# A change to a kernel

A Trainium2 kernel in raw Bass. Each change is traced through the code before it is run; then its result is given, and at the end why.

## The inputs

From the reference program:

~~~python
kernel_name = 'mk_cond_seq_d2_seqx_r4_4ecc62'
~~~

The reference program's inputs, by name, type and shape:

~~~text
x: float32 [16, 256, 256]
cond_1024: float32 [16, 256]
mask_BxS_bf1: bool [16, 256]
L0_cond_w_proj: float32 [512, 256]
L0_cond_b_proj: float32 [512]
L0_cond_rms_weight: float32 [256]
L1_cond_wq: float32 [256, 256]
L1_cond_bq: float32 [256]
L1_cond_wk: float32 [256, 256]
L1_cond_bk: float32 [256]
L1_cond_wv: float32 [256, 256]
L1_cond_bv: float32 [256]
L1_cond_wo: float32 [256, 256]
L1_cond_bo: float32 [256]
L1_cond_ln1_g: float32 [256]
L1_cond_ln1_b: float32 [256]
L1_cond_ada1_w: float32 [256, 512]
L1_cond_ada1_b: float32 [512]
L1_cond_ln2_g: float32 [256]
L1_cond_ln2_b: float32 [256]
L1_cond_ada2_w: float32 [256, 512]
L1_cond_ada2_b: float32 [512]
L1_cond_ff_w1: float32 [256, 1024]
L1_cond_ff_b1: float32 [1024]
L1_cond_ff_w2: float32 [1024, 256]
L1_cond_ff_b2: float32 [256]
~~~

## The kernel

This version passes the check below. Parts that the changes do not touch are left out, as marked.

~~~python
from contextlib import ExitStack
import numpy as np
import concourse.bass as bass
from concourse import mybir
F32 = mybir.dt.float32
F32R = mybir.dt.float32r
U8 = mybir.dt.uint8
ACT = mybir.ActivationFunctionType
ALU = mybir.AluOpType
AX = mybir.AxisListType
P = 128
NB, SEQ, D = 16, 256, 256
NH, HD = 16, 16
FF = 1024
NT = SEQ // P
KD = D // P
MF = FF // P
PAIRS = NH // 2
QUADS = NH // 4
STK = 64
VW = 32
EPS_RMS, EPS_LN, EPS_Q = 1e-6, 1e-5, 1e-5
ROUND = 1.5 * 2.0 ** 23
MASKED = 1e30
V_G, V_B, V_ADA, V_BV, V_F1, V_SPLIT, V_SEL = 0, 4, 8, 16, 18, 26, 27
V_ONE = V_SEL + NB
V_N = V_ONE + 1
R_QK, R_O, R_F, R_N = 0, 2 * D, 3 * D, 4 * D
SETUP_COND = 10
SETUP_WSUM = SETUP_COND + 1
SETUP_WQ = SETUP_WSUM + 2 * KD + 7
SETUP_EMB = SETUP_WQ + 4
SETUP_AFF = SETUP_EMB + 4
SETUP_ALL = SETUP_AFF + 6
PE_CT, PE_SUM, PE_EMB, PE_ADA, PE_BIAS = 1, 2, 3, 4, 5
def build(nc, x_in, cond, cond_t, mask, wproj_t, rows48, vecs, bias_row, rope, ident_in,
          wqkv_in, wo_in, ada1_in, ada2_in, w1_in, w2_in, out):
    with ExitStack() as ctx:
        def sb(name, shape, dt=F32):
            return ctx.enter_context(nc.sbuf_tensor(name, shape, dt))
        def pb(name, shape):
            return ctx.enter_context(nc.psum_tensor(name, shape, F32))
        def sem(name):
            return ctx.enter_context(nc.semaphore(name))
        X = sb("X", [P, NB * NT, D])
        wqkv = sb("wqkv", [P, 2, KD, 3 * D], F32R)
        wo = sb("wo", [P, 2, KD, D], F32R)
        w2 = sb("w2", [P, 2, MF, D], F32R)
        w1_raw = sb("w1_raw", [P, KD, FF])
        vec = sb("vec", [P, V_N])
        rope_sb = sb("rope_sb", [P, 2, NT, HD])
        ident = sb("ident", [P, P])
# ... lines 53 to 61 left out
        cqT = sb("cqT", [P, KD, 48])
        w_st = sb("w_st", [P, 4])
        r16 = sb("r16", [48, 3 * D])
        emb_r = sb("emb_r", [48, 2 * D], F32R)
        sel_b = sb("sel_b", [48, P], F32R)
        aff = sb("aff", [P, 2, 2 * KD, NB])
        aff_s = sb("aff_s", [P, 2, 2 * KD, NB])
        ss = sb("ss", [P, NT])
        ss2 = sb("ss2", [P, NT])
        rin = sb("rin", [P, NT])
        sq_junk = sb("sq_junk", [P, NT, D])
        bn = sb("bn", [P, NT, 6])
        mv = sb("mv", [P, NT, 2])
        var2 = sb("var2", [P, NT])
        rstd = sb("rstd", [P, NT])
        neg_half = sb("neg_half", [P, NT])
        eps_rms = sb("eps_rms", [P, NT])
        eps_ln = sb("eps_ln", [P, NT])
        wait_pad = sb("wait_pad", [P, 1])
        xh = sb("xh", [P, NT, D])
        hf = sb("hf", [P, KD, SEQ])
        hT = sb("hT", [P, 2, 2, KD, SEQ], F32R)
        rot = sb("rot", [P, NT, 2, 2 * D])
        qk = sb("qk", [P, NT, 2 * D])
        tok = sb("tok", [P, NT, 2, NH, STK], F32R)
        qst = sb("qst", [P, 2, PAIRS, SEQ], F32R)
        kst = sb("kst", [P, 2, PAIRS, SEQ], F32R)
        val = sb("val", [P, 2, NT, NH, VW])
        nmax = sb("nmax", [P, 2, NT, P])
        mrow = sb("mrow", [P, SEQ], F32R)
        prob = sb("prob", [P, 2, 4, NT, SEQ])
# ... lines 93 to 95 left out
        on = sb("on", [P, KD, SEQ])
# ... lines 97 to 99 left out
        mixed = nc.dram_tensor("mixed", (2, QUADS, P, SEQ), F32, kind="Internal").ap()
        rsums = nc.dram_tensor("rsums", (2, NH, SEQ), F32, kind="Internal").ap()
        prob_flat = prob[:].rearrange("p u h t n -> p (u h t n)")
        wp, wpq = (prob_flat[:, u * KD * 2 * D:(u + 1) * KD * 2 * D].rearrange("p (k n) -> p k n", k=KD) for u in range(2))
        ada_sb = [prob_flat[:, u * KD * 2 * D:(u + 1) * KD * 2 * D].rearrange("p (k n) -> p k n", k=KD) for u in (2, 3)]
        c16, cq16 = on[0:NB, 0, :], on[0:NB, 1, :]
        bv_cols = onf[:].rearrange("p k n -> p (k n)")[:, 0:KD * P].rearrange("p (k n) -> p k n", k=KD)
        emb, emb_h = xh[0:48].rearrange("p t n -> p (t n)"), onT[0:48, 0].rearrange("p k n -> p (k n)")
# ... lines 108 to 110 left out
        wqkv_raw = rot_flat[:, 0:KD * 3 * D].rearrange("p (k n) -> p k n", k=KD)
        wo_raw = rot_flat[:, KD * 3 * D:KD * 4 * D].rearrange("p (k n) -> p k n", k=KD)
        w2_raw = oT[:].rearrange("p u g n -> p (u g n)").rearrange("p (m n) -> p m n", m=MF)
        w1 = tok[:].rearrange("p t a h s -> p (t a h s)").rearrange("p (a k n) -> p a k n", a=2, k=KD)
        g_f = [src.rearrange("p (u m n) -> p u m n", u=2, m=2)[:, u] for src in (
            qk[:].rearrange("p t n -> p (t n)"), rot_flat[:, 2 * NT * D:4 * NT * D]) for u in range(2)]
        g_h, g_l = qst, kst
        yout = rot_flat[:, 0:2 * NT * D].rearrange("p (u t n) -> p u t n", u=2, t=NT)
        s1 = pb("s1", [P, 2, NT, SEQ])
        s2 = pb("s2", [P, 2, NT, SEQ])
        po = pb("po", [P, 2 * SEQ])
        mb = [pb(f"mb{i}", [P, 512]) for i in range(3)]
        ld = {k: sem("ld_" + k) for k in ("wp", "c16", "ident", "ada", "small", "wqkv", "w2", "w1")}
        x_loaded = [sem("x_loaded0"), sem("x_loaded1")]
        zeroed = sem("zeroed")
        dve_setup = sem("dve_setup")
        act_setup = sem("act_setup")
        pool_setup = sem("pool_setup")
        bias_ready, bo_added, b2_added = sem("bias_ready"), sem("bo_added"), sem("b2_added")
        pe_setup = sem("pe_setup")
        squared, rin_s, rin_ready, scaled, x1_ready = (sem(n) for n in ("squared", "rin_s", "rin_ready", "scaled", "x1_ready"))
        bn_s, mv_ready, rstd_s, rstd_ready, xh_ready = (sem(n) for n in ("bn_s", "mv_ready", "rstd_s", "rstd_ready", "xh_ready"))
        sel_ready, ab_done = sem("sel_ready"), sem("ab_done")
        xt_done, h_f, h_hi, hT_ready = (sem(n) for n in ("xt_done", "h_f", "h_hi", "hT_ready"))
        qk_done, rotated, summed, hi_ready, tok_ready = (sem(n) for n in ("qk_done", "rotated", "summed", "hi_ready", "tok_ready"))
        tq_done = [sem("tq_done0"), sem("tq_done1")]
        stk_ready = [sem("stk_ready0"), sem("stk_ready1")]
# ... lines 138 to 150 left out
        def ff_bank(m):
            return (s1, s2)[m // 4][:, m // 2 % 2, m % 2, :]
        def wait(eng, s, value):
            if not isinstance(value, int) or value > 0:
                eng.wait_ge(s, value)
        def pipeline(eng, iteration):
            for b in range(-3, 2):
                iteration(b, b % 2, b // 2)
            with eng.Fori(0, (NB - 5) // 2) as i:
                for u in range(2):
                    iteration(i * 2 + (2 + u), u, i + 1)
            for b in range(2 + (NB - 5) // 2 * 2, NB):
                iteration(b, b % 2, b // 2)
        def live(b):
            return not isinstance(b, int) or 0 <= b < NB
        def first(b):
            return isinstance(b, int) and b == -3
        def last(b):
            return isinstance(b, int) and b == NB - 1
        def feed_forward(eng, iteration):
            for n in range(1, 4):
                iteration(n, n % 2, n // 2)
            with eng.Fori(0, (NB - 5) // 2) as i:
                for u in range(2):
                    iteration(i * 2 + (4 + u), u, i + 2)
            for n in range(4 + (NB - 5) // 2 * 2, NB + 1):
                iteration(n, n % 2, n // 2)
        block = ctx.enter_context(nc.Block())
        def by(s, per, n):
            return lambda batch: (s, batch * per + n)
        USES = [(0, 1, by(stk_ready[1], 4, 1)), (1, 1, by(stk_ready[1], 4, 2)),
# ... lines 182 to 192 left out
        def bank(k):
            return mb[USES[k][0]]
        def bank_free(eng, b, k):
            m = USES[k][0]
            while True:
                b, k = (b, k - 1) if k else (b - 1, len(USES) - 1)
                if isinstance(b, int) and b < -3:
                    return
                if USES[k][0] == m and live(b + USES[k][1]):
                    break
            s, value = USES[k][2](b + USES[k][1])
            wait(eng, s, value)
        @block.sync
        def _(sp):
            sp.dma_start(c16, cond).then_inc(ld["c16"], 16)
            sp.dma_start(wp, wproj_t.rearrange("(k p) n -> p k n", p=P)).then_inc(ld["wp"], 16)
            sp.dma_start(ident[:], ident_in).then_inc(ld["ident"], 16)
            sp.dma_start(condT[:], cond_t.rearrange("(k p) n -> p k n", p=P)).then_inc(ld["ada"], 16)
            for n, a in enumerate((ada1_in, ada2_in)):
                sp.dma_start(ada_sb[n], a.rearrange("(k p) n -> p k n", p=P)).then_inc(ld["ada"], 16)
            sp.dma_start(r16[:], rows48).then_inc(ld["small"], 16)
            sp.dma_start(vec[:], vecs).then_inc(ld["small"], 16)
            sp.dma_start(rope_sb[:], rope).then_inc(ld["small"], 16)
            sp.dma_start(mask_u8[:], mask).then_inc(ld["small"], 16)
            sp.wait_ge(zeroed, 1)
            sp.dma_start(brow[0:1, :], bias_row).then_inc(ld["small"], 16)
            sp.dma_start(brow[32:33, :], bias_row).then_inc(ld["small"], 16)
            def load_x(b, par):
                sp.dma_start(X[:, bass.ds(b * NT, NT), :],
                             x_in[bass.ds(b * SEQ, SEQ), :].rearrange("(t p) n -> p t n", p=P)).then_inc(x_loaded[par], 16)
            load_x(0, 0)
            sp.dma_start(wqkv_raw, wqkv_in.rearrange("(k p) n -> p k n", p=P)).then_inc(ld["wqkv"], 16)
            load_x(1, 1)
            sp.dma_start(wo_raw, wo_in.rearrange("(k p) n -> p k n", p=P)).then_inc(ld["wqkv"], 16)
            sp.dma_start(w2_raw, w2_in.rearrange("(m p) n -> p m n", p=P)).then_inc(ld["w2"], 16)
            for b in (2, 3):
                sp.wait_ge(x_loaded[b % 2], 16)
                load_x(b, b % 2)
            sp.dma_start(w1_raw[:], w1_in.rearrange("(k p) n -> p k n", p=P)).then_inc(ld["w1"], 16)
            def maxima_to_stacks(par, u):
                for j in range(2):
                    sp.dma_start(qst[STK * j:STK * j + 1, par, 4 * u:4 * u + 4, :].bitcast(F32),
                                 mrow[32 * u + 4 * j:32 * u + 4 * j + 4, :].bitcast(F32)).then_inc(max_in[u], 16)
            def put_mixed(n, par, c):
                if live(n):
                    wait(sp, ot_ready, 4 * n + 2 * c + 2)
                    sp.dma_start(mixed[par, 2 * c:2 * c + 2].rearrange("g p n -> p g n"),
                                 oT[:, par, 2 * c:2 * c + 2, :]).then_inc(mix_put[c], 16)
                    for g in (2 * c, 2 * c + 1):
                        sp.dma_start(sums[32 * g:32 * g + 32, :], oT[HD:P:VW, par, g, :]).then_inc(sums_in, 16)
            def get_mixed(n, par, c):
                if live(n):
                    wait(sp, mix_put[c], 16 * (n + 1))
                    wait(sp, on_f, n)
                    rows = mixed[par, 2 * c:2 * c + 2].rearrange("g (j r) n -> (g j) r n", r=VW)
                    sp.dma_start(on[:, c, :], rows[:, 0:HD, :]).then_inc(mix_in[c], 16)
            def put_rsum(n, par):
                if live(n):
                    wait(sp, rsum_ready, n + 1)
                    sp.dma_start(rsums[par].rearrange("h (k n) -> (h k) n", k=8), rsum[:]).then_inc(rsum_put, 16)
            def get_rsum(n, par):
                if live(n):
                    wait(sp, rsum_put, 16 * (n + 1))
                    for c in range(KD):
                        rows = rsums[par, 8 * c:8 * c + 8].rearrange("h (o n) -> h o n", o=1)
                        sp.dma_start(rbc[:, c, :], rows.to_broadcast([8, HD, SEQ])).then_inc(rsum_in, 16)
            def iteration(b, par, hb):
                put_mixed(b - 1, 1 - par, 1)
# ... lines 261 to 279 left out
            def store(n, par, hn):
                if live(n - 1):
                    wait(sp, y_ready, n)
                    sp.dma_start(out[bass.ds((n - 1) * SEQ, SEQ), :].rearrange("(t p) n -> p t n", p=P),
                                 yout[:, 1 - par]).then_inc(stored[1 - par], 16)
            feed_forward(sp, store)
            for s in stored:
                sp.wait_ge(s, 16 * NB // 2)
        @block.gpsimd
        def _(pool):
            g = nc.gpsimd
            g.memset(brow, 0.0).then_inc(zeroed, 1)
            g.memset(cqT[:], 0.0).then_inc(zeroed, 1)
            g.memset(all_ones[:], 1.0).then_inc(zeroed, 1)
            g.memset(neg_half[:], -0.5).then_inc(zeroed, 1)
            g.memset(eps_rms[:], EPS_RMS).then_inc(zeroed, 1)
            g.memset(eps_ln[:], EPS_LN).then_inc(zeroed, 1)
            g.memset(nmax[:], 0.0).then_inc(zeroed, 1)
            g.memset(tok[:].bitcast(F32), 0.0).then_inc(zeroed, 1)
            g.memset(val[:], 0.0).then_inc(zeroed, 1)
            pool.wait_ge(zeroed, 9)
            g.memset(tok[:, :, 0, :, 1:2].bitcast(F32), 1.0).then_inc(zeroed, 1)
            g.memset(tok[:, :, 1, :, 0:1].bitcast(F32), 1.0).then_inc(zeroed, 1)
            pool.wait_ge(zeroed, 11)
            def on_lower(n):
                if live(n):
                    wait(pool, on_hi, n + 1)
                    g.tensor_tensor(onT[:, 1], onf[:], onT[:, 0].bitcast(F32), ALU.subtract).then_inc(ont_ready, 1)
            def iteration(b, par, hb):
                f, s, l = b + 2, b + 1, b + 3
                def inverse_rms():
                    if live(l):
                        wait(pool, squared, l + 1)
                        g.tensor_tensor(ss2[:], ss[:], eps_rms[:], ALU.add).then_inc(rin_s, 1)
                        wait(pool, rin_s, l + 1)
                        wait(pool, scaled, l)
                        g.tensor_tensor(rin[:], ss2[:], neg_half[:, 0:NT], ALU.pow).then_inc(rin_ready, 1)
                if live(l):
                    wait(pool, ab_done, l)
                    g.tensor_copy(sel_b[:], vec[0:48, bass.ds(l + V_SEL, 1)].to_broadcast([48, P])).then_inc(sel_ready, 1)
                if first(b):
                    inverse_rms()
                if live(f):
                    wait(pool, h_hi, f + 1)
                    g.tensor_tensor(hT[:, par, 1], hf[:], hT[:, par, 0].bitcast(F32), ALU.subtract).then_inc(hT_ready, 1)
                def add_bo():
                    if live(f):
                        if isinstance(f, int) and f == 0:
                            pool.wait_ge(bias_ready, 1)
                        wait(pool, xh_ready, f + 1)
                        x1 = X[:, bass.ds(f * NT, NT), :]
                        g.tensor_tensor(x1, x1, bias_sb[:, 0:1, :].to_broadcast([P, NT, D]), ALU.add).then_inc(bo_added, 1)
                early = isinstance(b, int) and b < 0
                if not early:
                    add_bo()
                if not first(b):
                    inverse_rms()
                def add(t):
                    if live(f):
                        wait(pool, rotated, 2 * f + t + 1)
                        wait(pool, hi_ready, 2 * (f - 1) + t + 1)
                        g.tensor_tensor(qk[:, t, :], rot[:, t, 0, :], rot[:, t, 1, :], ALU.add).then_inc(summed, 1)
                if live(s):
                    wait(pool, pv_done, 4 * b)
                    for t in range(NT):
                        m = g.tensor_copy(val[:, 1 - par, t, :, HD:HD + 1],
                                          mask_f[:, bass.ds(s, 1), t:t + 1].to_broadcast([P, NH, 1]))
                    m.then_inc(vmask_ready, 1)
                add(0)
                add(1)
                if first(b):
                    for n, (w, raw) in enumerate(((wqkv[:], wqkv_raw), (wo[:], wo_raw), (w2[:], w2_raw))):
                        pool.wait_ge(act_setup, n + 1)
                        g.tensor_tensor(w[:, 1], raw, w[:, 0].bitcast(F32), ALU.subtract).then_inc(pool_setup, 1)
                def lower(t):
                    if live(f):
                        wait(pool, hi_ready, 2 * f + t + 1)
                        slots = tok[:, t].rearrange("p a h (s e) -> p a h s e", e=HD)
                        src = qk[:, t, :].rearrange("p (a h e) -> p a h e", a=2, e=HD)
                        g.tensor_tensor(slots[:, 0, :, 3, :], src[:, 0], slots[:, 0, :, 1, :].bitcast(F32), ALU.subtract)
                        g.tensor_tensor(slots[:, 1, :, 2, :], src[:, 1], slots[:, 1, :, 1, :].bitcast(F32), ALU.subtract)
                        g.tensor_copy(slots[:, 1, :, 0, 1:2],
                                      mask_b[:, bass.ds(f, 1), t:t + 1].to_broadcast([P, NH, 1])).then_inc(tok_ready, 1)
                lower(0)
                lower(1)
                if live(l):
                    wait(pool, mv_ready, l + 1)
                    g.tensor_tensor(var2[:], mv[:, :, 1], eps_ln[:], ALU.add).then_inc(rstd_s, 1)
                    wait(pool, rstd_s, l + 1)
                    wait(pool, xh_ready, l)
                    g.tensor_tensor(rstd[:], var2[:], neg_half[:], ALU.pow).then_inc(rstd_ready, 1)
                if early:
                    add_bo()
                if last(b):
                    rstd2(0)
                    pool.wait_ge(act_setup, 4)
                    g.tensor_tensor(w1[:, 1], w1_raw[:], w1[:, 0].bitcast(F32), ALU.subtract).then_inc(pool_setup, 1)
                    h2_lower(0, 0)
                on_lower(b - 1)
                if last(b):
                    rstd2(1)
            pool.wait_ge(ld["small"], 16 * 6)
            def rstd2(n):
                if live(n):
                    wait(pool, mv2_ready, n + 1)
                    g.tensor_tensor(var2[:], mv[:, :, 1], eps_ln[:], ALU.add).then_inc(rstd2_s, 1)
                    wait(pool, rstd2_s, n + 1)
                    wait(pool, xh2_ready, n)
                    g.tensor_tensor(rstd[:], var2[:], neg_half[:], ALU.pow).then_inc(rstd2_ready, 1)
            def h2_lower(n, par):
                if live(n):
                    wait(pool, h2_hi, n + 1)
                    g.tensor_tensor(hT[:, par, 1], hf[:], hT[:, par, 0].bitcast(F32), ALU.subtract).then_inc(h2T_ready, 1)
            def g_lower(n, par, i):
                if live(n):
                    wait(pool, g_hi, 4 * n + i + 1)
                    m = slice(2 * i, 2 * i + 2)
                    g.tensor_tensor(g_l[:, par, m, :], g_f[i], g_h[:, par, m, :].bitcast(F32), ALU.subtract).then_inc(g_ready, 1)
            def add_b2(n):
                if live(n):
                    wait(pool, xh2_ready, n + 1)
                    x2 = X[:, bass.ds(n * NT, NT), :]
                    g.tensor_tensor(x2, x2, bias_sb[:, 1:2, :].to_broadcast([P, NT, D]), ALU.add).then_inc(b2_added, 1)
            def ff_iteration(n, par, hn):
                rstd2(n + 1)
                g_lower(n, par, 0)
                g_lower(n, par, 1)
                h2_lower(n + 1, 1 - par)
                g_lower(n, par, 2)
                add_b2(n - 1)
                g_lower(n, par, 3)
# ... lines 411 to 419 left out
        def _(act):
            def exp(b, p):
                if live(b):
                    wait(act, s2_done, 8 * b + p + 1)
                    if p % 2 == 0:
                        wait(act, pv_done, 4 * b + p // 2 - 1)
                    nc.scalar.activation(prob[:, (p // 2) % 2, 2 * (p % 2):2 * (p % 2) + 2].rearrange("p j t n -> p (j t n)"),
                                         s2[:].rearrange("p j t n -> p (j t n)"), ACT.Exp,
                                         scale=1.0 / float(np.sqrt(HD))).then_inc(exped, 1)
            def mix_out(b, par, g):
                if live(b):
                    wait(act, pv_done, 4 * b + g + 1)
                    if g == 0:
                        for put in mix_put:
                            wait(act, put, 16 * (b - 1))
                        wait(act, sums_in, 16 * QUADS * (b - 1))
                    nc.scalar.copy(oT[:, par, g, :], po[:, 0:SEQ]).then_inc(ot_ready, 1)
            def stack(n, par, u, w):
                if live(n):
                    t, keys = w // 2, w % 2
                    src = bank((U_STK0, U_STK1)[u][w])[:].rearrange("p (i n) -> p i n", i=4)
                    wait(act, tq_done[u], 4 * n + w + 1)
                    wait(act, s2_done, 8 * (n - 2) + 4 * (u + 1))
                    nc.scalar.copy((qst, kst)[keys][:, par, 4 * u:4 * u + 4, t * P:(t + 1) * P], src).then_inc(stk_ready[u], 1)
            def hi(f, t):
                if live(f):
                    wait(act, summed, 2 * f + t + 1)
                    wait(act, tq_done[1], 4 * (f - 1) + 2 * t + 2)
                    slots = tok[:, t].rearrange("p a h (s e) -> p a h s e", e=HD)
                    src = qk[:, t, :].rearrange("p (a h o e) -> p a h o e", a=2, o=1, e=HD)
                    nc.scalar.copy(slots[:, 0, :, 1:3, :], src[:, 0].to_broadcast([P, NH, 2, HD]))
                    nc.scalar.copy(slots[:, 1, :, 1:4:2, :],
                                   src[:, 1].to_broadcast([P, NH, 2, HD])).then_inc(hi_ready, 1)
            def affine2(n, src):
                if live(n):
                    wait(act, xt2_done, n + 1)
                    wait(act, h2T_ready, n)
                    for k in range(KD):
                        a = nc.scalar.activation(hf[:, k, :], src[:, k * SEQ:(k + 1) * SEQ], ACT.Identity,
                                                 bias=aff[:, 1, KD + k, bass.ds(n, 1)], scale=aff[:, 0, KD + k, bass.ds(n, 1)])
                    a.then_inc(h2_f, 1)
            def gelu(n, i):
                if live(n):
                    wait(act, f1_done, 4 * n + i + 1)
                    wait(act, g_ready, 4 * (n - 1) + i + 1)
                    for u in range(2):
                        m = 2 * i + u
                        a = nc.scalar.activation(g_f[i][:, u, :], ff_bank(m), ACT.Gelu, bias=vec[:, V_F1 + m:V_F1 + m + 1])
                    a.then_inc(gelued, 1)
            def ff_iteration(n, par, hn):
                gelu(n, 0)
                gelu(n, 1)
                affine2(n + 1, mb[1])
                gelu(n, 2)
                gelu(n, 3)
            def iteration(b, par, hb):
                f, s, l = b + 2, b + 1, b + 3
                if isinstance(b, int) and b == 0:
                    act.wait_ge(pool_setup, 3)
                exp(b, 0)
                mix_out(b - 1, 1 - par, 3)
                stack(s, 1 - par, 1, 0)
                stack(s, 1 - par, 1, 1)
                exp(b, 1)
                stack(s, 1 - par, 1, 2)
                stack(s, 1 - par, 1, 3)
                if live(l):
                    wait(act, x_loaded[1 - par], (hb + 2 + par) * 16)
                    wait(act, rin_ready, l)
                    for t in range(NT):
                        q = nc.scalar.activation(sq_junk[:, t, :], X[:, bass.ds(l * NT + t, 1), :].rearrange("p o n -> p (o n)"),
                                                 ACT.Square, scale=1.0 / float(np.sqrt(D)), accum_out=ss[:, t:t + 1])
                    q.then_inc(squared, 1)
                if first(b):
                    act.wait_ge(ld["wqkv"], 32)
                    nc.scalar.copy(wqkv[:, 0], wqkv_raw).then_inc(act_setup, 1)
                    nc.scalar.copy(wo[:, 0], wo_raw).then_inc(act_setup, 1)
                    act.wait_ge(ld["w2"], 16)
                    nc.scalar.copy(w2[:, 0], w2_raw).then_inc(act_setup, 1)
                    act.wait_ge(dve_setup, SETUP_AFF)
                exp(b, 2)
                if last(b):
                    affine2(0, x2_bank0)
                exp(b, 3)
                mix_out(b, par, 0)
                hi(f, 0)
                exp(b, 4)
                hi(f, 1)
                exp(b, 5)
                mix_out(b, par, 1)
                stack(f, par, 0, 0)
                stack(f, par, 0, 1)
# ... lines 512 to 516 left out
                if last(b + 1):
                    act.wait_ge(ld["w1"], 16)
                    act.wait_ge(tq_done[1], 4 * NB)
                    nc.scalar.copy(w1[:, 0], w1_raw[:]).then_inc(act_setup, 1)
                if last(b):
                    act.wait_ge(summed, 2 * NB)
                    act.wait_ge(tok_ready, 2 * NB)
                if live(l):
                    wait(act, xt_done, l + 1)
                    wait(act, hT_ready, l)
                    for k in range(KD):
                        a = nc.scalar.activation(hf[:, k, :], bank(U_XT)[:, k * SEQ:(k + 1) * SEQ], ACT.Identity,
                                                 bias=aff[:, 1, k, bass.ds(l, 1)], scale=aff[:, 0, k, bass.ds(l, 1)])
                    a.then_inc(h_f, 1)
            pipeline(act, iteration)
            affine2(1, mb[1])
            mix_out(NB - 1, 1, 3)
            gelu(0, 0)
            gelu(0, 1)
            gelu(0, 2)
            gelu(0, 3)
            feed_forward(act, ff_iteration)
        @block.vector
        def _(dve):
            v = nc.vector
            count = [0]
            def step(ins):
                count[0] += 1
                ins.then_inc(dve_setup, 1)
                dve.wait_ge(dve_setup, count[0])
            dve.wait_ge(ld["c16"], 16)
            step(v.tensor_reduce(c_st[:, 0:1], c16, AX.X, ALU.max, apply_absolute_value=True))
            step(v.tensor_scalar(c_st[:, 0:1], c_st[:, 0:1], EPS_Q, None, ALU.max))
# ... lines 550 to 557 left out
            assert count[0] == SETUP_COND
            dve.wait_ge(ld["wp"], 16)
            step(v.tensor_reduce(w_st[:, 0:1], wp, AX.XY, ALU.add, apply_absolute_value=True))
            assert count[0] == SETUP_WSUM
            dve.wait_ge(pe_setup, PE_CT)
            dve.wait_ge(zeroed, 3)
            for k in range(KD):
                for o in (0, 32):
                    step(v.tensor_copy(cqT[:, k, o:o + NB], mb[0][:, k * NB:(k + 1) * NB]))
            dve.wait_ge(pe_setup, PE_SUM)
            step(v.tensor_scalar(w_st[:, 1:2], mb[1][:, 0:1], 1.0 / (2 * D * D), EPS_Q, ALU.mult, ALU.max))
            step(v.reciprocal(w_st[:, 2:3], w_st[:, 1:2]))
            step(v.tensor_scalar(wpq, wp, w_st[:, 2:3], ROUND, ALU.mult, ALU.add))
            step(v.tensor_scalar(wpq, wpq, ROUND, 1.0, ALU.subtract, ALU.min))
            step(v.tensor_scalar(wpq, wpq, -1.0, w_st[:, 1:2], ALU.max, ALU.mult))
            step(v.tensor_tensor(wpq, wpq, wp, ALU.subtract))
            step(v.tensor_tensor(wpq, wpq, wp, ALU.add))
            assert count[0] == SETUP_WQ
            dve.wait_ge(ld["small"], 16 * 6)
            dve.wait_ge(pe_setup, PE_EMB)
            step(v.tensor_tensor(emb, mb[2][0:48, :], r16[:, 0:2 * D], ALU.add))
            step(v.scalar_tensor_tensor(out=emb[:, 0:D], in0=emb[:, 0:D], scalar=1.0, in1=r16[:, 2 * D:3 * D],
                                        op0=ALU.add, op1=ALU.mult))
            step(v.tensor_copy(emb_h, emb))
            step(v.scalar_tensor_tensor(out=emb_r[:], in0=emb_h.bitcast(F32), scalar=vec[0:48, V_SPLIT:V_SPLIT + 1], in1=emb,
                                        op0=ALU.mult, op1=ALU.add))
            assert count[0] == SETUP_EMB
            dve.wait_ge(pe_setup, PE_ADA)
            def column(c, n):
                return vec[:, c:c + n].rearrange("p (m o) -> p m o", o=1).to_broadcast([P, n, NB])
            step(v.tensor_tensor(aff_s[:].rearrange("p s m b -> p (s m) b"), po[:, 0:8 * NB].rearrange("p (m b) -> p m b", b=NB),
                                 column(V_ADA, 8), ALU.add))
            step(v.scalar_tensor_tensor(out=aff[:, 0], in0=aff_s[:, 1], scalar=1.0, in1=column(V_G, 4), op0=ALU.add, op1=ALU.mult))
            step(v.scalar_tensor_tensor(out=aff[:, 1], in0=aff_s[:, 1], scalar=1.0, in1=column(V_B, 4), op0=ALU.add, op1=ALU.mult))
            step(v.tensor_tensor(aff[:, 1], aff[:, 1], aff_s[:, 0], ALU.add))
            assert count[0] == SETUP_AFF
            def setup_rest():
                step(v.tensor_copy(brow_h, brow))
                step(v.scalar_tensor_tensor(out=brow_r[:], in0=brow_h.bitcast(F32), scalar=vec[:, V_SPLIT:V_SPLIT + 1], in1=brow,
                                            op0=ALU.mult, op1=ALU.add))
                dve.wait_ge(zeroed, 11)
                step(v.tensor_copy(ones_r[:], vec[:, V_ONE:V_ONE + 1].to_broadcast([P, P])))
                step(v.tensor_copy(mask_f[:], mask_u8[:]))
                step(v.tensor_scalar(mask_b[:], mask_f[:], -1.0, MASKED, ALU.add, ALU.mult))
                step(v.tensor_copy(bv_cols, vec[:, V_BV:V_BV + KD].rearrange("p (k o) -> p k o", o=1).to_broadcast([P, KD, P])))
                assert count[0] == SETUP_ALL
                dve.wait_ge(pool_setup, 3)
            def maxima(s, p):
                if live(s):
                    u, i = p // 4, p % 4
                    wait(dve, s1_done, 8 * s + p + 1)
                    if i == 0:
                        wait(dve, mt_done, 2 * (s - 1) + u + 1)
                    dst = nmax[:, u].rearrange("p t (j i) -> p j t i", i=4)
                    v.tensor_reduce(dst[:, 8 * u:8 * u + 2, :, i:i + 1], s1[:], AX.X, ALU.max, negate=True).then_inc(maxed, 1)
            def maxima_row(n, u):
                if live(n):
                    wait(dve, mt_done, 2 * n + u + 1)
                    wait(dve, max_in[u], 32 * n)
                    v.tensor_copy(mrow[32 * u:32 * u + 8, :], bank((U_MT0, U_MT1)[u])[32 * u:32 * u + 8, 0:SEQ]).then_inc(mrow_ready, 1)
            def rotate(f, t):
                if live(f):
# ... lines 620 to 625 left out
                    v.tensor_tensor(rot[:, t, 1, :].rearrange("p (h i two) -> p h i two", i=HD // 2, two=2), swap,
                                    rope_sb[:, 1, t:t + 1, :].rearrange("p o (i two) -> p o i two", two=2)
                                    .to_broadcast([P, 2 * NH, HD // 2, 2]), ALU.mult).then_inc(rotated, 1)
            def invert(n):
                if live(n):
                    wait(dve, sums_in, 16 * QUADS * (n + 1))
                    wait(dve, rsum_put, 16 * n)
                    v.reciprocal(rsum[:], sums[:]).then_inc(rsum_ready, 1)
            def normalise(n):
                if live(n):
                    for c in range(KD):
                        wait(dve, mix_in[c], 16 * (n + 1))
                    wait(dve, rsum_in, 16 * KD * (n + 1))
                    wait(dve, ont_ready, n)
                    v.tensor_tensor(onf[:], on[:], rbc[:], ALU.mult).then_inc(on_f, 1)
            def on_upper(n):
                if live(n):
                    wait(dve, on_f, n + 1)
                    wait(dve, wo_done, n)
                    v.tensor_copy(onT[:, 0], onf[:]).then_inc(on_hi, 1)
            def residual(n):
                if live(n):
                    wait(dve, wo_done, n + 1)
                    wait(dve, bo_added, n + 1)
                    x2 = X[:, bass.ds(n * NT, NT), :]
                    v.tensor_tensor(x2, bank(U_WO)[:].rearrange("p (t n) -> p t n", t=NT), x2, ALU.add).then_inc(x2_ready, 1)
            def iteration(b, par, hb):
                f, s, l = b + 2, b + 1, b + 3
# ... lines 654 to 665 left out
                if live(l):
# ... lines 667 to 674 left out
                    x1 = X[:, bass.ds(l * NT, NT), :]
                    v.tensor_tensor(x1, x1, ab[:, 1].to_broadcast([P, NT, D]), ALU.add).then_inc(x1_ready, 1)
                if isinstance(f, int) and f == 0:
                    dve.wait_ge(pe_setup, PE_BIAS)
                    v.tensor_copy(bias_sb[:].rearrange("p a n -> p (a n)"),
                                  s1[:, 0].rearrange("p t n -> p (t n)")).then_inc(bias_ready, 1)
# ... lines 681 to 697 left out
                if live(l):
                    wait(dve, x1_ready, l + 1)
                    v.tensor_copy(wait_pad[:], ident[:, 0:1])
                    for t in range(NT):
                        a = v.bn_stats(bn[:, t, :], X[:, bass.ds(l * NT + t, 1), :].rearrange("p o n -> p (o n)"))
                    a.then_inc(bn_s, 1)
                    wait(dve, bn_s, l + 1)
                    v.tensor_copy(wait_pad[:], ident[:, 0:1])
                    for t in range(NT):
                        a = v.bn_aggr(mv[:, t, :], bn[:, t, :])
# ... lines 708 to 723 left out
            def h2_upper(n, par):
                if live(n):
                    wait(dve, h2_f, n + 1)
                    wait(dve, f1_done, 4 * (n - 1))
                    v.tensor_copy(hT[:, par, 0], hf[:]).then_inc(h2_hi, 1)
            def norm2(n):
                if live(n):
# ... lines 731 to 733 left out
                    wait(dve, bn2_s, n + 1)
                    v.tensor_copy(wait_pad[:], ident[:, 0:1])
                    for t in range(NT):
                        a = v.bn_aggr(mv[:, t, :], bn[:, t, :])
# ... lines 738 to 744 left out
            def g_upper(n, par, i):
                if live(n):
                    if i == 0:
                        wait(dve, f2_done, n - 1)
                    wait(dve, gelued, 4 * n + i + 1)
                    v.tensor_copy(g_h[:, par, 2 * i:2 * i + 2, :], g_f[i]).then_inc(g_hi, 1)
            def ff_iteration(n, par, hn):
# ... lines 752 to 759 left out
                if live(n - 1):
# ... lines 761 to 763 left out
                    v.tensor_tensor(yout[:, 1 - par], mb[2 * (1 - par)][:].rearrange("p (t n) -> p t n", t=NT),
                                    X[:, bass.ds((n - 1) * NT, NT), :], ALU.add).then_inc(y_ready, 1)
            pipeline(dve, iteration)
            h2_upper(1, 1)
# ... lines 768 to 779 left out
        def _(pe):
            def mm(o, lhs, rhs, start=True, stop=True):
                return nc.tensor.matmul(o, lhs, rhs, start=start, stop=stop, skip_group_check=True)
            def mm3(o, lhs, rhs, start=True, stop=True):
                mm(o, lhs[0], rhs[0], start, False)
                mm(o, lhs[0], rhs[1], False, False)
                return mm(o, lhs[1], rhs[0], False, stop)
            pe.wait_ge(ld["ident"], 16)
            pe.wait_ge(dve_setup, SETUP_COND)
            for k in range(KD):
                a = nc.tensor.transpose(mb[0][:, k * NB:(k + 1) * NB], cq16[:, k * P:(k + 1) * P], ident[0:NB, 0:NB])
            a.then_inc(pe_setup, 1)
            pe.wait_ge(zeroed, 3)
            pe.wait_ge(dve_setup, SETUP_WSUM)
            mm(mb[1][:, 0:1], all_ones[:], w_st[:, 0:1]).then_inc(pe_setup, 1)
            pe.wait_ge(ld["ada"], 48)
            for n in range(2):
                if n == 1:
                    pe.wait_ge(dve_setup, SETUP_WQ)
                    for k in range(KD):
                        a = mm(mb[2][0:48, :], cqT[:, k, :], wpq[:, k, :], k == 0, k == KD - 1)
                    a.then_inc(pe_setup, 1)
                for m in range(4):
                    c = (m // KD * 2 + n) * KD + m % KD
                    for k in range(KD):
                        a = mm(po[:, c * NB:(c + 1) * NB], ada_sb[n][:, k, m * P:(m + 1) * P],
                               condT[:, k, :], k == 0, k == KD - 1)
            a.then_inc(pe_setup, 1)
            pe.wait_ge(dve_setup, SETUP_EMB)
            def scores(b, par, p):
                if live(b):
                    if p % 4 == 0:
                        wait(pe, max_in[p // 4], 32 * (b + 1))
                    wait(pe, exped, 8 * b + p)
                    for t in range(NT):
                        for j in range(2):
                            r = slice(STK * j, STK * (j + 1))
                            a = mm(s2[:, j, t, :], kst[r, par, p, t * P:(t + 1) * P], qst[r, par, p, :])
                    a.then_inc(s2_done, 1)
            def scores_for_max(s, par, p):
                if live(s):
# ... lines 821 to 842 left out
            def stack(b, n, u, w):
                if live(n):
                    t, keys, k = w // 2, w % 2, (U_STK0, U_STK1)[u][w]
                    if u == 0 and keys == 0:
                        wait(pe, tok_ready, 2 * n + t + 1)
                    bank_free(pe, b, k)
                    src = tok[:, t, keys].rearrange("p (i j) s -> p i (j s)", j=2).bitcast(F32)
                    for i in range(4):
                        a = nc.tensor.transpose(bank(k)[:, i * P:(i + 1) * P], src[:, 4 * u + i, :], ident[:])
                    a.then_inc(tq_done[u], 1)
            def maxima_t(b, n, u):
                if live(n):
                    k = (U_MT0, U_MT1)[u]
                    wait(pe, maxed, 8 * n + 4 * (u + 1))
                    bank_free(pe, b, k)
                    for t in range(NT):
                        a = nc.tensor.transpose(bank(k)[:, t * P:(t + 1) * P], nmax[:, u, t, :], ident[:])
                    a.then_inc(mt_done, 1)
            def project_qk(b, f, par, t):
                if live(f):
                    if isinstance(f, int) and f == 0 and t == 0:
                        pe.wait_ge(dve_setup, SETUP_ALL)
                        rows = s1[:, 0].rearrange("p t n -> p (t n)")
                        mm(rows, ones_r[:], brow_r[:, R_O:R_N], True, False)
                        for k in range(KD):
                            a = mm(rows[:, 0:D], bv_cols[:, k, :], wo_raw[:, k, :], False, k == KD - 1)
                        a.then_inc(pe_setup, 1)
                        pe.wait_ge(pool_setup, 2)
                    if t == 0:
                        wait(pe, hT_ready, f + 1)
                    bank_free(pe, b, U_QK[t])
                    for k in range(KD):
                        mm3(bank(U_QK[t])[:], [hT[:, par, a, k, t * P:(t + 1) * P] for a in (0, 1)],
                            [wqkv[:, a, k, 0:2 * D] for a in (0, 1)], k == 0, False)
                    mm(bank(U_QK[t])[:], ones_r[:], brow_r[:, R_QK:R_QK + 2 * D], False, True).then_inc(qk_done, 1)
            def project_v(b, s, par):
                if live(s):
                    bank_free(pe, b, U_V)
                    for t in range(NT):
                        for k in range(KD):
                            a = mm3(bank(U_V)[:, t * D:(t + 1) * D], [hT[:, par, a, k, t * P:(t + 1) * P] for a in (0, 1)],
                                    [wqkv[:, a, k, 2 * D:3 * D] for a in (0, 1)], k == 0, k == KD - 1)
                    a.then_inc(v_done, 1)
            def project_out(b, n):
                if live(n):
                    wait(pe, ont_ready, n + 1)
                    bank_free(pe, b, U_WO)
                    for t in range(NT):
                        o = bank(U_WO)[:, t * D:(t + 1) * D]
                        for k in range(KD):
                            a = mm3(o, [onT[:, a, k, t * P:(t + 1) * P] for a in (0, 1)], [wo[:, a, k, :] for a in (0, 1)],
                                    k == 0, k == KD - 1)
                    a.then_inc(wo_done, 1)
            def rows_ab(b, l):
                if live(l):
                    wait(pe, sel_ready, l + 1)
                    bank_free(pe, b, U_AB)
                    mm(bank(U_AB)[:], sel_b[:], emb_r[:]).then_inc(ab_done, 1)
            def x_t(b, l):
                if live(l):
                    wait(pe, xh_ready, l + 1)
                    bank_free(pe, b, U_XT)
                    for k in range(KD):
                        for t in range(NT):
                            a = nc.tensor.transpose(bank(U_XT)[:, k * SEQ + t * P:k * SEQ + (t + 1) * P],
                                                    xh[:, t, k * P:(k + 1) * P], ident[:])
                    a.then_inc(xt_done, 1)
            def iteration(b, par, hb):
                f, s, l, odd = b + 2, b + 1, b + 3, 1 - par
                def attend(p):
                    scores(b, par, p)
                    scores_for_max(s, odd, p)
                    if p == 0:
                        mix(b - 1, odd, 3)
                    elif p % 2 == 0:
                        mix(b, par, p // 2 - 1)
                    if last(b) and p >= 5 and p < 7:
                        pe.wait_ge(pool_setup, 4)
                        ff1(0, 0, p - 5)
# ... lines 922 to 949 left out
            def x2_t(n, dst):
                if live(n):
                    wait(pe, xh2_ready, n + 1)
                    wait(pe, h2_f, n)
                    for k in range(KD):
                        for t in range(NT):
                            a = nc.tensor.transpose(dst[:, k * SEQ + t * P:k * SEQ + (t + 1) * P],
                                                    xh[:, t, k * P:(k + 1) * P], ident[:])
                    a.then_inc(xt2_done, 1)
            def ff1(n, par, i):
                if live(n):
                    if i == 0:
                        wait(pe, h2T_ready, n + 1)
                    wait(pe, gelued, 4 * (n - 1) + i + 1)
                    for m in (2 * i, 2 * i + 1):
                        for k in range(KD):
                            a = mm3(ff_bank(m), [w1[:, a, k, m * P:(m + 1) * P] for a in (0, 1)],
                                    [hT[:, par, a, k, :] for a in (0, 1)], k == 0, k == KD - 1)
                    a.then_inc(f1_done, 1)
# ... lines 969 to 996 left out
def kernel(**inputs):
# ... lines 998 to 1000 left out
    def columns(v):
        return v.reshape(-1, P).T
# ... lines 1003 to 1039 left out
    for name, v in ins.items():
        arrays[f"in_{name}"] = v = np.ascontiguousarray(v)
        args.append(nc.dram_tensor(f"in_{name}", v.shape, mybir.dt.from_np(v.dtype), kind="ExternalInput").ap())
    args.append(nc.dram_tensor("out_0", (NB * SEQ, D), F32, kind="ExternalOutput").ap())
# ... lines 1044 to 1047 left out
~~~

## The check

Each version is built for the chip and then run in the instruction-level simulator with its race detector on. The run must end, and the outputs must be finite and agree with the reference within bounds. A version can fail by a data race, a semaphore race, a deadlock, NaN or inf, wrong values, a read of memory that it has not written, or a refusal by the build. The simulator fills memory that was never written with NaN and refuses most reads of bytes that still belong to an earlier tile.

## Change 1, to the kernel above

~~~diff
--- before.py
+++ after.py
@@ -28,11 +28,11 @@
 R_QK, R_O, R_F, R_N = 0, 2 * D, 3 * D, 4 * D
 SETUP_COND = 10
 SETUP_WSUM = SETUP_COND + 1
-SETUP_WQ = SETUP_WSUM + 2 * KD + 7
-SETUP_EMB = SETUP_WQ + 4
-SETUP_AFF = SETUP_EMB + 4
-SETUP_ALL = SETUP_AFF + 6
-PE_CT, PE_SUM, PE_EMB, PE_ADA, PE_BIAS = 1, 2, 3, 4, 5
+SETUP_WQ = SETUP_WSUM + 2 * KD + 2 + 5 * KD
+SETUP_AFF = SETUP_WQ + 4
+SETUP_EMB = SETUP_AFF + 2
+SETUP_ALL = SETUP_EMB + 1 + 6
+PE_CT, PE_SUM, PE_ADA, PE_EMB, PE_BIAS = 1, 2, 3, 4, 5
 def build(nc, x_in, cond, cond_t, mask, wproj_t, rows48, vecs, bias_row, rope, ident_in,
           wqkv_in, wo_in, ada1_in, ada2_in, w1_in, w2_in, out):
     with ExitStack() as ctx:
@@ -77,6 +77,7 @@
         neg_half = sb("neg_half", [P, NT])
         eps_rms = sb("eps_rms", [P, NT])
         eps_ln = sb("eps_ln", [P, NT])
+        zero_col = sb("zero_col", [P, 1])
         wait_pad = sb("wait_pad", [P, 1])
         xh = sb("xh", [P, NT, D])
         hf = sb("hf", [P, KD, SEQ])
@@ -120,9 +121,10 @@
         s2 = pb("s2", [P, 2, NT, SEQ])
         po = pb("po", [P, 2 * SEQ])
         mb = [pb(f"mb{i}", [P, 512]) for i in range(3)]
-        ld = {k: sem("ld_" + k) for k in ("wp", "c16", "ident", "ada", "small", "wqkv", "w2", "w1")}
+        ld = {k: sem("ld_" + k) for k in ("wp", "c16", "ident", "ada", "small", "wqkv", "wo", "w2", "w1")}
         x_loaded = [sem("x_loaded0"), sem("x_loaded1")]
-        zeroed = sem("zeroed")
+        zeroed, cleared = sem("zeroed"), sem("cleared")
+        emb_hi, w2_split = sem("emb_hi"), sem("w2_split")
         dve_setup = sem("dve_setup")
         act_setup = sem("act_setup")
         pool_setup = sem("pool_setup")
@@ -223,7 +225,7 @@
             load_x(0, 0)
             sp.dma_start(wqkv_raw, wqkv_in.rearrange("(k p) n -> p k n", p=P)).then_inc(ld["wqkv"], 16)
             load_x(1, 1)
-            sp.dma_start(wo_raw, wo_in.rearrange("(k p) n -> p k n", p=P)).then_inc(ld["wqkv"], 16)
+            sp.dma_start(wo_raw, wo_in.rearrange("(k p) n -> p k n", p=P)).then_inc(ld["wo"], 16)
             sp.dma_start(w2_raw, w2_in.rearrange("(m p) n -> p m n", p=P)).then_inc(ld["w2"], 16)
             for b in (2, 3):
                 sp.wait_ge(x_loaded[b % 2], 16)
@@ -294,13 +296,12 @@
             g.memset(neg_half[:], -0.5).then_inc(zeroed, 1)
             g.memset(eps_rms[:], EPS_RMS).then_inc(zeroed, 1)
             g.memset(eps_ln[:], EPS_LN).then_inc(zeroed, 1)
+            g.memset(zero_col[:], 0.0).then_inc(zeroed, 1)
             g.memset(nmax[:], 0.0).then_inc(zeroed, 1)
-            g.memset(tok[:].bitcast(F32), 0.0).then_inc(zeroed, 1)
-            g.memset(val[:], 0.0).then_inc(zeroed, 1)
-            pool.wait_ge(zeroed, 9)
+            pool.wait_ge(cleared, 2)
             g.memset(tok[:, :, 0, :, 1:2].bitcast(F32), 1.0).then_inc(zeroed, 1)
             g.memset(tok[:, :, 1, :, 0:1].bitcast(F32), 1.0).then_inc(zeroed, 1)
-            pool.wait_ge(zeroed, 11)
+            pool.wait_ge(zeroed, 10)
             def on_lower(n):
                 if live(n):
                     wait(pool, on_hi, n + 1)
@@ -348,7 +349,7 @@
                 add(0)
                 add(1)
                 if first(b):
-                    for n, (w, raw) in enumerate(((wqkv[:], wqkv_raw), (wo[:], wo_raw), (w2[:], w2_raw))):
+                    for n, (w, raw) in enumerate(((wqkv[:], wqkv_raw), (wo[:], wo_raw))):
                         pool.wait_ge(act_setup, n + 1)
                         g.tensor_tensor(w[:, 1], raw, w[:, 0].bitcast(F32), ALU.subtract).then_inc(pool_setup, 1)
                 def lower(t):
@@ -370,6 +371,9 @@
                     g.tensor_tensor(rstd[:], var2[:], neg_half[:], ALU.pow).then_inc(rstd_ready, 1)
                 if early:
                     add_bo()
+                if isinstance(b, int) and b == -1:
+                    pool.wait_ge(act_setup, 3)
+                    g.tensor_tensor(w2[:, 1], w2_raw, w2[:, 0].bitcast(F32), ALU.subtract).then_inc(pool_setup, 1)
                 if last(b):
                     rstd2(0)
                     pool.wait_ge(act_setup, 4)
@@ -491,12 +495,16 @@
                                                  ACT.Square, scale=1.0 / float(np.sqrt(D)), accum_out=ss[:, t:t + 1])
                     q.then_inc(squared, 1)
                 if first(b):
-                    act.wait_ge(ld["wqkv"], 32)
+                    act.wait_ge(ld["wqkv"], 16)
                     nc.scalar.copy(wqkv[:, 0], wqkv_raw).then_inc(act_setup, 1)
+                    act.wait_ge(dve_setup, SETUP_EMB)
+                    nc.scalar.copy(emb_h, emb).then_inc(emb_hi, 1)
+                    act.wait_ge(ld["wo"], 16)
                     nc.scalar.copy(wo[:, 0], wo_raw).then_inc(act_setup, 1)
+                    act.wait_ge(dve_setup, SETUP_AFF)
+                if isinstance(b, int) and b == -2:
                     act.wait_ge(ld["w2"], 16)
                     nc.scalar.copy(w2[:, 0], w2_raw).then_inc(act_setup, 1)
-                    act.wait_ge(dve_setup, SETUP_AFF)
                 exp(b, 2)
                 if last(b):
                     affine2(0, x2_bank0)
@@ -528,6 +536,9 @@
                         a = nc.scalar.activation(hf[:, k, :], bank(U_XT)[:, k * SEQ:(k + 1) * SEQ], ACT.Identity,
                                                  bias=aff[:, 1, k, bass.ds(l, 1)], scale=aff[:, 0, k, bass.ds(l, 1)])
                     a.then_inc(h_f, 1)
+            act.wait_ge(zeroed, 7)
+            nc.scalar.copy(tok[:].rearrange("p t a h s -> p (t a h s)"), zero_col[:].to_broadcast([P, NT * 2 * NH * STK])).then_inc(cleared, 1)
+            nc.scalar.copy(val[:].rearrange("p u t h s -> p (u t h s)"), zero_col[:].to_broadcast([P, 2 * NT * NH * VW])).then_inc(cleared, 1)
             pipeline(act, iteration)
             affine2(1, mb[1])
             mix_out(NB - 1, 1, 3)
@@ -567,21 +578,14 @@
             dve.wait_ge(pe_setup, PE_SUM)
             step(v.tensor_scalar(w_st[:, 1:2], mb[1][:, 0:1], 1.0 / (2 * D * D), EPS_Q, ALU.mult, ALU.max))
             step(v.reciprocal(w_st[:, 2:3], w_st[:, 1:2]))
-            step(v.tensor_scalar(wpq, wp, w_st[:, 2:3], ROUND, ALU.mult, ALU.add))
-            step(v.tensor_scalar(wpq, wpq, ROUND, 1.0, ALU.subtract, ALU.min))
-            step(v.tensor_scalar(wpq, wpq, -1.0, w_st[:, 1:2], ALU.max, ALU.mult))
-            step(v.tensor_tensor(wpq, wpq, wp, ALU.subtract))
-            step(v.tensor_tensor(wpq, wpq, wp, ALU.add))
+            for k in range(KD):
+                step(v.tensor_scalar(wpq[:, k], wp[:, k], w_st[:, 2:3], ROUND, ALU.mult, ALU.add))
+                step(v.tensor_scalar(wpq[:, k], wpq[:, k], ROUND, 1.0, ALU.subtract, ALU.min))
+                step(v.tensor_scalar(wpq[:, k], wpq[:, k], -1.0, w_st[:, 1:2], ALU.max, ALU.mult))
+                step(v.tensor_tensor(wpq[:, k], wpq[:, k], wp[:, k], ALU.subtract))
+                step(v.tensor_tensor(wpq[:, k], wpq[:, k], wp[:, k], ALU.add))
             assert count[0] == SETUP_WQ
             dve.wait_ge(ld["small"], 16 * 6)
-            dve.wait_ge(pe_setup, PE_EMB)
-            step(v.tensor_tensor(emb, mb[2][0:48, :], r16[:, 0:2 * D], ALU.add))
-            step(v.scalar_tensor_tensor(out=emb[:, 0:D], in0=emb[:, 0:D], scalar=1.0, in1=r16[:, 2 * D:3 * D],
-                                        op0=ALU.add, op1=ALU.mult))
-            step(v.tensor_copy(emb_h, emb))
-            step(v.scalar_tensor_tensor(out=emb_r[:], in0=emb_h.bitcast(F32), scalar=vec[0:48, V_SPLIT:V_SPLIT + 1], in1=emb,
-                                        op0=ALU.mult, op1=ALU.add))
-            assert count[0] == SETUP_EMB
             dve.wait_ge(pe_setup, PE_ADA)
             def column(c, n):
                 return vec[:, c:c + n].rearrange("p (m o) -> p m o", o=1).to_broadcast([P, n, NB])
@@ -591,17 +595,25 @@
             step(v.scalar_tensor_tensor(out=aff[:, 1], in0=aff_s[:, 1], scalar=1.0, in1=column(V_B, 4), op0=ALU.add, op1=ALU.mult))
             step(v.tensor_tensor(aff[:, 1], aff[:, 1], aff_s[:, 0], ALU.add))
             assert count[0] == SETUP_AFF
+            dve.wait_ge(pe_setup, PE_EMB)
+            step(v.tensor_tensor(emb, mb[2][0:48, :], r16[:, 0:2 * D], ALU.add))
+            step(v.scalar_tensor_tensor(out=emb[:, 0:D], in0=emb[:, 0:D], scalar=1.0, in1=r16[:, 2 * D:3 * D],
+                                        op0=ALU.add, op1=ALU.mult))
+            assert count[0] == SETUP_EMB
+            dve.wait_ge(emb_hi, 1)
+            step(v.scalar_tensor_tensor(out=emb_r[:], in0=emb_h.bitcast(F32), scalar=vec[0:48, V_SPLIT:V_SPLIT + 1], in1=emb,
+                                        op0=ALU.mult, op1=ALU.add))
             def setup_rest():
                 step(v.tensor_copy(brow_h, brow))
                 step(v.scalar_tensor_tensor(out=brow_r[:], in0=brow_h.bitcast(F32), scalar=vec[:, V_SPLIT:V_SPLIT + 1], in1=brow,
                                             op0=ALU.mult, op1=ALU.add))
-                dve.wait_ge(zeroed, 11)
+                dve.wait_ge(zeroed, 10)
                 step(v.tensor_copy(ones_r[:], vec[:, V_ONE:V_ONE + 1].to_broadcast([P, P])))
                 step(v.tensor_copy(mask_f[:], mask_u8[:]))
                 step(v.tensor_scalar(mask_b[:], mask_f[:], -1.0, MASKED, ALU.add, ALU.mult))
                 step(v.tensor_copy(bv_cols, vec[:, V_BV:V_BV + KD].rearrange("p (k o) -> p k o", o=1).to_broadcast([P, KD, P])))
                 assert count[0] == SETUP_ALL
-                dve.wait_ge(pool_setup, 3)
+                dve.wait_ge(pool_setup, 2)
             def maxima(s, p):
                 if live(s):
                     u, i = p // 4, p % 4
@@ -794,18 +806,17 @@
             mm(mb[1][:, 0:1], all_ones[:], w_st[:, 0:1]).then_inc(pe_setup, 1)
             pe.wait_ge(ld["ada"], 48)
             for n in range(2):
-                if n == 1:
-                    pe.wait_ge(dve_setup, SETUP_WQ)
-                    for k in range(KD):
-                        a = mm(mb[2][0:48, :], cqT[:, k, :], wpq[:, k, :], k == 0, k == KD - 1)
-                    a.then_inc(pe_setup, 1)
                 for m in range(4):
                     c = (m // KD * 2 + n) * KD + m % KD
                     for k in range(KD):
                         a = mm(po[:, c * NB:(c + 1) * NB], ada_sb[n][:, k, m * P:(m + 1) * P],
                                condT[:, k, :], k == 0, k == KD - 1)
             a.then_inc(pe_setup, 1)
-            pe.wait_ge(dve_setup, SETUP_EMB)
+            for k in range(KD):
+                pe.wait_ge(dve_setup, SETUP_WQ - 5 * (KD - 1 - k))
+                a = mm(mb[2][0:48, :], cqT[:, k, :], wpq[:, k, :], k == 0, k == KD - 1)
+            a.then_inc(pe_setup, 1)
+            pe.wait_ge(dve_setup, SETUP_EMB + 1)
             def scores(b, par, p):
                 if live(b):
                     if p % 4 == 0:
~~~

### Trace

1. The hunks in order.
 - Constants: SETUP_WQ = WSUM+2·KD+2+5·KD. AFF now precedes EMB, and PE_ADA=3, PE_EMB=4.
 - New `zero_col` [128,1]; new semaphores `ld["wo"]`, `cleared`, `emb_hi`, `w2_split`.
 - SP: the `wo_raw` load increments `ld["wo"]`.
 - Pool: a `zero_col` memset is added, the `tok` and `val` memsets go, and the waits become `cleared` 2 and `zeroed` 10.
 - Pool: the `w2` low half moves from b=-3 to b=-1.
 - ACT: the `wqkv` wait drops to 16, `emb_h` is copied here, and the `w2` copy moves to b=-2.
 - ACT: `tok` and `val` are cleared before the pipeline.
 - DVE: `wpq` is made per k, the affine part precedes `emb`, the `emb_h` copy is removed, and `pool_setup` is awaited at 2.
 - PE: the ada matmuls come first, then the `mb[2]` product with a wait per k, then a wait for SETUP_EMB+1.

2. Do the DVE counts match the asserts? COND=10 and WSUM=11. Four `cqT` copies, the scale, the reciprocal and ten `wpq` steps give 27 = 11+4+2+10. Four affine steps give AFF=31. Two `emb` steps give EMB=33. The `emb_r` step is 34, and six steps in `setup_rest` reach 40 = 33+1+6. All three asserts hold.

3. PE's waits against those counts. For k=0 the wait is 27-5=22, after the first five `wpq` steps. For k=1 it is 27. Each slice is complete, because `step` waits for its own increment. `cqT` was finished at count 15. `wpq[:, k]` and `wp[:, k]` are separate slices, so DVE writing slice 1 while PE reads slice 0 touches different bytes. `w_st[:, 2:3]` is made before either.

4. Are there PSUM conflicts from the swap? s1 and s2 take two banks each, po one and the three mb one each: eight in all. DVE reads po after PE_ADA=3 while PE writes `mb[2]`: different banks. PE increments pe_setup in the order transpose 1, sum 2, ada 3, emb 4, and `a.then_inc` for ada sits on its last matmul. `mb[2]` is read by the first `emb` step, after PE_EMB. PE next passes SETUP_EMB+1=34, so both po and `mb[2]` have been read before PE reuses them. The po groups close one by one in issue order; the `mb[2]` group has k==0 as its start and its bank to itself.

5. `emb_h` changes engine. Who orders it? DVE writes `emb` (an alias of `xh`) up to count 33. ACT runs `act.wait_ge(dve_setup, SETUP_EMB)`, copies into `emb_h` (48×512 in `onT`), then increments `emb_hi`. DVE's `dve.wait_ge(emb_hi, 1)` precedes the read of `emb_h`. Any later DVE write of `xh` or `onT` comes after that wait. The ACT read of `emb` is therefore closed against the overwrite too. An F32R output from an ACT copy is the form already used for `wqkv[:, 0]`.
 The upper rows of `emb_r` are rounded by DVE, while the lower rows subtract ACT's rounding. Could that shift values? Both are writes to the same F32R type. A difference in the last kept bit would be the only effect; the Trainium skill does not say that the two engines round alike. A small doubt remains.

6. Can this exchange deadlock? ACT at b=-3 has l=0: `x_loaded[0]` at (−2+2+1)·16=16, and rin_ready at 0 is skipped. Then it waits for `ld["wqkv"]` and dve_setup 33. DVE needs only PE, Pool's `zeroed` 3 and loads to get there. PE needs only DVE and loads. No circle is formed.

7. `zeroed`: brow 1, cqT 2, all_ones 3, neg_half 4, eps_rms 5, eps_ln 6, zero_col 7, nmax 8. ACT waits for 7, so `zero_col` is written. Pool's two one-column memsets bring it to 10 after `pool.wait_ge(cleared, 2)`. DVE's wait for 10 is the full count. SP's 1 and PE's 3 keep their meaning. Pool waits for ACT, and ACT waits for memsets issued earlier on Pool: no cycle.

8. Operands of the clears: `tok` is 2·2·16·64=4096 per partition and `val` 2·2·16·32=2048, matching the broadcast shapes. Both are SBUF on ACT, and a zero-step source is also used by `hi`. Is ACT's own later write to `tok` in `hi` ordered? It waits for `summed`, which Pool increments after `cleared` 2 and `zeroed` 10. DVE users of `val` follow `zeroed` 10 if `setup_rest` precedes them; its call is in lines left out. Pool's mask writes to `val` follow its own wait.

9. The `wo` load. ACT copies after `ld["wo"]` 16, act_setup becomes 2, and Pool's second split gives pool_setup 2. DVE's reduced wait covers both `wqkv_raw` and `wo_raw`, which occupy rot columns 0–1535 and 1536–2047, before rot is written.
 PE's bias product reads `wo_raw` with no direct load wait. Pool's first `rstd_ready` follows its wait for act_setup 2 in program order. `x_t` for l=0 waits for `xh_ready` 1, which rests on that rstd (its DVE wait is left out). The path thus still includes the load.

10. `w2_raw` aliases oT. Who could overwrite it before the late split? ACT copies at b=-2 (act_setup 3), and Pool subtracts at b=-1 (pool_setup 3). ACT's first oT write is `mix_out(0, 0, 0)`, after `act.wait_ge(pool_setup, 3)` at b=0. DVE has no printed write to oT, so its reduction from 3 to 2 opens nothing there. PE's first feed-forward waits for pool_setup 4, which contains 3. The `w1` copy remains act_setup 4.

11. Does the late split make a cycle? ACT at b=0 waits for Pool's end of b=-1. There Pool needs hi_ready for f=1 and mv_ready 3, both produced by b=-1 work, and xh_ready 2, produced by b=-2 work. ACT's tail at b=-1 already waits for xt_done 3, which rests on Pool's rstd for l=2, issued just before the new block. What is added is `add_bo` for f=1 (xh_ready 2) and the split (act_setup 3 from b=-2). Neither needs ACT at b=0.

12. `w2_split` is never waited on, so it is harmless. Space grows by one [128,1] column; the total cannot be formed, because allocations are left out. Middle and last trips of the pipeline are unchanged.

13. No printed line yields a fault. The riskiest access is ACT's oT write at b=0 over `w2_raw`, closed by `act.wait_ge(pool_setup, 3)`; next is `emb_h`, closed by `emb_hi`. The remaining doubts are the mixed rounding and left-out lines. The forecast is a pass.

Verdict before the run: it passes the check (chance of passing: 86 in 100).

### Result

The version passed the check. It also gave the right result on a Trainium2 chip.

## Why change 1 passed

A near version failed with a semaphore race:

~~~text
SemaphoreRace: Activation (I-1002) waits for semaphore $105 ld_wqkv >= 16, which can be met by SP (I-66) (incremented it to 16) and also by SP (I-68) (incremented it to 32): on hardware the wait may pass after either.
~~~

From that version to this one:

~~~diff
--- before.py
+++ after.py
@@ -122,5 +122,5 @@
         po = pb("po", [P, 2 * SEQ])
         mb = [pb(f"mb{i}", [P, 512]) for i in range(3)]
-        ld = {k: sem("ld_" + k) for k in ("wp", "c16", "ident", "ada", "small", "wqkv", "w2", "w1")}
+        ld = {k: sem("ld_" + k) for k in ("wp", "c16", "ident", "ada", "small", "wqkv", "wo", "w2", "w1")}
         x_loaded = [sem("x_loaded0"), sem("x_loaded1")]
         zeroed, cleared = sem("zeroed"), sem("cleared")
@@ -226,5 +226,5 @@
             sp.dma_start(wqkv_raw, wqkv_in.rearrange("(k p) n -> p k n", p=P)).then_inc(ld["wqkv"], 16)
             load_x(1, 1)
-            sp.dma_start(wo_raw, wo_in.rearrange("(k p) n -> p k n", p=P)).then_inc(ld["wqkv"], 16)
+            sp.dma_start(wo_raw, wo_in.rearrange("(k p) n -> p k n", p=P)).then_inc(ld["wo"], 16)
             sp.dma_start(w2_raw, w2_in.rearrange("(m p) n -> p m n", p=P)).then_inc(ld["w2"], 16)
             for b in (2, 3):
@@ -500,5 +500,5 @@
                     act.wait_ge(dve_setup, SETUP_EMB)
                     nc.scalar.copy(emb_h, emb).then_inc(emb_hi, 1)
-                    act.wait_ge(ld["wqkv"], 32)
+                    act.wait_ge(ld["wo"], 16)
                     nc.scalar.copy(wo[:, 0], wo_raw).then_inc(act_setup, 1)
                     act.wait_ge(dve_setup, SETUP_AFF)
~~~

The change splits one wait on two weight loads into two. Before it, ACT waited `act.wait_ge(ld["wqkv"], 32)`, which only both increments of 16 can meet. Now ACT copies `wqkv_raw` as soon as its own load is in, so it waits for 16.

That was the easiest place to break. In the near version both the `wqkv_raw` and the `wo_raw` load still increment `ld["wqkv"]`. The message says that the wait `ld_wqkv >= 16` can be met by SP (I-66) or by SP (I-68). They are likely the `wqkv_raw` and `wo_raw` loads, since the differing lines give `ld["wo"]` to the second.

The line that keeps the change right is `.then_inc(ld["wo"], 16)` on the `wo_raw` load, with `act.wait_ge(ld["wo"], 16)` before its copy. Each semaphore then has one load, and 16 means that this load is complete.

The rule that a wait may not be met by different increments that nothing orders comes from the message. The Trainium skill's DMA page gives the chip's reason: two DMAs in flight on one semaphore can fill the count together before the first has fully landed. The near version on a chip is not run.

The trace in hindsight. The forecast was right. Step 9 comes nearest: it says that ACT copies `wo_raw` after `ld["wo"]` 16, but it never asks whether the lowered `ld["wqkv"]` wait has a single source, which is what the near version turns on.

Step 11 is false in "rstd for l=2, issued just before the new block": at b=-1 the code issues `add_bo()` between them. The step names that addition itself, so its conclusion stands. Step 2 miscounts in "All three asserts hold": the code has six such asserts, four of them from SETUP_WQ on, and all hold. Step 6 is false in "PE needs only DVE and loads": PE also runs `pe.wait_ge(zeroed, 3)`. Pool's first three memsets meet that wait without ACT, so no circle is formed.

The pass settles the doubt about mixed rounding for this check; the chip run also gave the right result. Steps 8, 9 and 10 leaned partly on left-out lines.

To carry over. When a wait on a semaphore shared by several DMA loads is lowered so that work starts after the first load, check that the loads no longer share it, or that each later load is ordered after that wait or after the first load's increment: for such a lowered wait, loads that nothing orders need their own semaphores.
